# Attention-output transpose moved to spare columns of PSUM bank 4, its evacuation moved from ScalarE to VectorE, and an early Gelu_apprx_tanh activation added

A Trainium2 kernel in raw Bass, reviewed for correctness before it was run.

## The reference

~~~python
import numpy as np
import jax
import jax.numpy as jnp
def _softmax(x, axis=-1):
    return jax.nn.softmax(x, axis=axis)
def _gelu(x):
    return jax.nn.gelu(x, approximate=True)
def _silu(x):
    return jax.nn.silu(x)
def _sigmoid(x):
    return jax.nn.sigmoid(x)
def _layernorm(x, axis=-1, eps=1e-05):
    m = jnp.mean(x, axis=axis, keepdims=True)
    v = jnp.var(x, axis=axis, keepdims=True)
    return (x - m) / jnp.sqrt(v + eps)
def _scatter_add(tgt, idx, src, axis=0):
    return tgt.at[idx].add(src)
def _segment_sum(src, seg, n):
    return jax.ops.segment_sum(src, seg, n)
kernel_name = 'mk_lm_tower_d1_tok_ids256_r4_a9478b'
def setup_inputs(seed: int=0):
    np.random.seed(seed)
    _w = jnp.asarray
    def _rec_inputs():
        import jax
        import jax.numpy as jnp
        _rk = jax.random.key(seed)
        x = jax.random.randint(jax.random.fold_in(_rk, 1), (128, 128), 0, 100001, jnp.int32)
        return x
    x = _rec_inputs()
    def _L0_tok_setup():
        import jax, jax.numpy as jnp
        import numpy as np
        NUM_ITEMS = 25000
        D = 64
        FOURIER_DIM = 64
        VISIT_DIM = 24
        RESIDUAL_SCALE = 0.1
        LN_EPS = 1e-05
        def _layer_norm(x, gamma, beta):
            mu = jnp.mean(x, axis=-1, keepdims=True)
            var = jnp.mean(jnp.square(x - mu), axis=-1, keepdims=True)
            return (x - mu) * jax.lax.rsqrt(var + LN_EPS) * gamma + beta
        key = jax.random.key(seed)
        ks = jax.random.split(key, 12)
        item_ids = jax.random.randint(ks[0], (128, 512), 0, NUM_ITEMS + 1)
        emb_table = 0.02 * jax.random.normal(ks[1], (NUM_ITEMS + 1, D), dtype=jnp.float32)
        emb_table = emb_table.at[0].set(0.0)
        geo_table = jax.random.normal(ks[2], (NUM_ITEMS + 1, FOURIER_DIM), dtype=jnp.float32)
        visit_table = jax.random.uniform(ks[3], (NUM_ITEMS + 1, VISIT_DIM), dtype=jnp.float32)
        def xavier(k, fan_in, fan_out):
            lim = np.sqrt(6.0 / (fan_in + fan_out))
            return jax.random.uniform(k, (fan_in, fan_out), jnp.float32, -lim, lim)
        w_item = xavier(ks[4], D, D)
        b_item = jnp.zeros((D,), jnp.float32)
        w_geo = xavier(ks[5], FOURIER_DIM, D)
        b_geo = jnp.zeros((D,), jnp.float32)
        w_visit = xavier(ks[6], VISIT_DIM, D)
        b_visit = jnp.zeros((D,), jnp.float32)
        w_fuse = xavier(ks[7], 3 * D, D)
        b_fuse = jnp.zeros((D,), jnp.float32)
        ln_gamma = jnp.ones((D,), jnp.float32)
        ln_beta = jnp.zeros((D,), jnp.float32)
        return dict(item_ids=item_ids, emb_table=emb_table, geo_table=geo_table, visit_table=visit_table, w_item=w_item, b_item=b_item, w_geo=w_geo, b_geo=b_geo, w_visit=w_visit, b_visit=b_visit, w_fuse=w_fuse, b_fuse=b_fuse, ln_gamma=ln_gamma, ln_beta=ln_beta)
    _L0_tok_all = _L0_tok_setup()
    _L0_tok_in = {k: v for k, v in _L0_tok_all.items() if k in ('emb_table', 'geo_table', 'visit_table', 'w_item', 'b_item', 'w_geo', 'b_geo', 'w_visit', 'b_visit', 'w_fuse', 'b_fuse', 'ln_gamma', 'ln_beta')}
    del _L0_tok_all
    def _L0_attn_setup():
        import jax, jax.numpy as jnp
        import numpy as np
        DIM = 64
        HEADS = 4
        HEAD_DIM = DIM // HEADS
        SCALE = HEAD_DIM ** (-0.5)
        key = jax.random.key(seed)
        ks = jax.random.split(key, 9)
        B, N, C = (2, 1024, DIM)
        x = jax.random.normal(ks[0], (B, N, C), dtype=jnp.float32)
        lim = np.sqrt(6.0 / (C + C)).astype(np.float32)
        def w(k):
            return jax.random.uniform(k, (C, C), dtype=jnp.float32, minval=-lim, maxval=lim)
        return {'x': x, 'Wq': w(ks[1]), 'bq': jnp.zeros((C,), jnp.float32), 'Wk': w(ks[2]), 'bk': jnp.zeros((C,), jnp.float32), 'Wv': w(ks[3]), 'bv': jnp.zeros((C,), jnp.float32), 'Wo': w(ks[4]), 'bo': jnp.zeros((C,), jnp.float32)}
    _L0_attn_all = _L0_attn_setup()
    _L0_attn_in = {k: v for k, v in _L0_attn_all.items() if k in ('Wq', 'bq', 'Wk', 'bk', 'Wv', 'bv', 'Wo', 'bo')}
    del _L0_attn_all
    def _L0_ffn_setup():
        import jax, jax.numpy as jnp
        import numpy as np
        B, S, D = (8, 1024, 64)
        H = 4 * D
        CAPACITY = 0.5
        key = jax.random.key(seed)
        ks = jax.random.split(key, 6)
        x = jax.random.normal(ks[0], (B, S, D), dtype=jnp.float32)
        attention_mask = jnp.zeros((B, 1, 1, S), dtype=jnp.float32)
        wr = jax.random.normal(ks[1], (D, 1), dtype=jnp.float32) * 0.02
        br = jnp.zeros((1,), dtype=jnp.float32)
        w1 = jax.random.normal(ks[2], (D, H), dtype=jnp.float32) * 0.02
        b1 = jnp.zeros((H,), dtype=jnp.float32)
        w2 = jax.random.normal(ks[3], (H, D), dtype=jnp.float32) * 0.02
        b2 = jnp.zeros((D,), dtype=jnp.float32)
        return {'x': x, 'attention_mask': attention_mask, 'wr': wr, 'br': br, 'w1': w1, 'b1': b1, 'w2': w2, 'b2': b2}
    _L0_ffn_all = _L0_ffn_setup()
    _L0_ffn_in = {k: v for k, v in _L0_ffn_all.items() if k in ('attention_mask', 'wr', 'br', 'w1', 'b1', 'w2', 'b2')}
    del _L0_ffn_all
    return {'x': x, 'L0_tok_emb_table': _L0_tok_in['emb_table'], 'L0_tok_geo_table': _L0_tok_in['geo_table'], 'L0_tok_visit_table': _L0_tok_in['visit_table'], 'L0_tok_w_item': _L0_tok_in['w_item'], 'L0_tok_b_item': _L0_tok_in['b_item'], 'L0_tok_w_geo': _L0_tok_in['w_geo'], 'L0_tok_b_geo': _L0_tok_in['b_geo'], 'L0_tok_w_visit': _L0_tok_in['w_visit'], 'L0_tok_b_visit': _L0_tok_in['b_visit'], 'L0_tok_w_fuse': _L0_tok_in['w_fuse'], 'L0_tok_b_fuse': _L0_tok_in['b_fuse'], 'L0_tok_ln_gamma': _L0_tok_in['ln_gamma'], 'L0_tok_ln_beta': _L0_tok_in['ln_beta'], 'L0_attn_Wq': _L0_attn_in['Wq'], 'L0_attn_bq': _L0_attn_in['bq'], 'L0_attn_Wk': _L0_attn_in['Wk'], 'L0_attn_bk': _L0_attn_in['bk'], 'L0_attn_Wv': _L0_attn_in['Wv'], 'L0_attn_bv': _L0_attn_in['bv'], 'L0_attn_Wo': _L0_attn_in['Wo'], 'L0_attn_bo': _L0_attn_in['bo'], 'L0_ffn_attention_mask': _L0_ffn_in['attention_mask'], 'L0_ffn_wr': _L0_ffn_in['wr'], 'L0_ffn_br': _L0_ffn_in['br'], 'L0_ffn_w1': _L0_ffn_in['w1'], 'L0_ffn_b1': _L0_ffn_in['b1'], 'L0_ffn_w2': _L0_ffn_in['w2'], 'L0_ffn_b2': _L0_ffn_in['b2']}
def reference(x, L0_tok_emb_table, L0_tok_geo_table, L0_tok_visit_table, L0_tok_w_item, L0_tok_b_item, L0_tok_w_geo, L0_tok_b_geo, L0_tok_w_visit, L0_tok_b_visit, L0_tok_w_fuse, L0_tok_b_fuse, L0_tok_ln_gamma, L0_tok_ln_beta, L0_attn_Wq, L0_attn_bq, L0_attn_Wk, L0_attn_bk, L0_attn_Wv, L0_attn_bv, L0_attn_Wo, L0_attn_bo, L0_ffn_attention_mask, L0_ffn_wr, L0_ffn_br, L0_ffn_w1, L0_ffn_b1, L0_ffn_w2, L0_ffn_b2):
    import jax
    import jax.numpy as jnp
    def _L0_tok_ref(item_ids, emb_table, geo_table, visit_table, w_item, b_item, w_geo, b_geo, w_visit, b_visit, w_fuse, b_fuse, ln_gamma, ln_beta):
        import jax, jax.numpy as jnp
        import numpy as np
        NUM_ITEMS = 25000
        D = 64
        FOURIER_DIM = 64
        VISIT_DIM = 24
        RESIDUAL_SCALE = 0.1
        LN_EPS = 1e-05
        def _layer_norm(x, gamma, beta):
            mu = jnp.mean(x, axis=-1, keepdims=True)
            var = jnp.mean(jnp.square(x - mu), axis=-1, keepdims=True)
            return (x - mu) * jax.lax.rsqrt(var + LN_EPS) * gamma + beta
        gelu = lambda x: jax.nn.gelu(x, approximate=False)
        safe_ids = jnp.clip(item_ids, 0, emb_table.shape[0] - 1)
        item_emb = emb_table[safe_ids]
        fourier_feat = geo_table[safe_ids]
        visit_feat = visit_table[safe_ids]
        item_h = gelu(item_emb @ w_item + b_item)
        geo_h = gelu(fourier_feat @ w_geo + b_geo)
        visit_h = gelu(visit_feat @ w_visit + b_visit)
        cat = jnp.concatenate([item_h, geo_h, visit_h], axis=-1)
        fused = _layer_norm(gelu(cat @ w_fuse + b_fuse), ln_gamma, ln_beta)
        valid_mask = (item_ids != 0)[..., None].astype(fused.dtype)
        fused = fused * valid_mask
        return item_emb + RESIDUAL_SCALE * fused
    def _L0_attn_ref(x, Wq, bq, Wk, bk, Wv, bv, Wo, bo):
        import jax, jax.numpy as jnp
        import numpy as np
        DIM = 64
        HEADS = 4
        HEAD_DIM = DIM // HEADS
        SCALE = HEAD_DIM ** (-0.5)
        B, N, C = x.shape
        x = jnp.clip(x, -10000.0, 10000.0)
        def heads(t):
            return t.reshape(B, N, HEADS, HEAD_DIM).transpose(0, 2, 1, 3)
        q = heads((x @ Wq.T + bq).astype(jnp.float32))
        k = heads((x @ Wk.T + bk).astype(jnp.float32))
        v = heads((x @ Wv.T + bv).astype(jnp.float32))
        attn = jnp.einsum('bhnd,bhmd->bhnm', q, k) * SCALE
        attn = jax.nn.softmax(attn, axis=-1)
        out = jnp.einsum('bhnm,bhmd->bhnd', attn, v)
        out = out.transpose(0, 2, 1, 3).reshape(B, N, C)
        out = out.astype(jnp.bfloat16).astype(jnp.float32)
        return out @ Wo.T + bo
    def _L0_ffn_ref(x, attention_mask, wr, br, w1, b1, w2, b2):
        import jax, jax.numpy as jnp
        import numpy as np
        B, S, D = (8, 1024, 64)
        H = 4 * D
        CAPACITY = 0.5
        b, s, d = x.shape
        weights = (jnp.einsum('bsd,do->bso', x, wr) + br)[..., 0]
        k = max(1, int(CAPACITY * s))
        kk = k - 1 if k > 1 else 1
        _, idx = jax.lax.top_k(weights, k)
        sel_idx = idx[:, :kk]
        sel = jnp.take_along_axis(x, sel_idx[:, :, None], axis=1)
        h = jax.nn.gelu(jnp.einsum('bkd,dh->bkh', sel, w1) + b1)
        y = jnp.einsum('bkh,hd->bkd', h, w2) + b2
        w_sel = jnp.take_along_axis(weights, sel_idx, axis=1)
        y = y * w_sel[..., None]
        batch_idx = jnp.arange(b)[:, None]
        processed = jnp.zeros_like(x).at[batch_idx, sel_idx].set(y)
        return processed + x
    h = _L0_tok_ref(x, L0_tok_emb_table, L0_tok_geo_table, L0_tok_visit_table, L0_tok_w_item, L0_tok_b_item, L0_tok_w_geo, L0_tok_b_geo, L0_tok_w_visit, L0_tok_b_visit, L0_tok_w_fuse, L0_tok_b_fuse, L0_tok_ln_gamma, L0_tok_ln_beta)
    h = h + _L0_attn_ref(_layernorm(h, axis=-1), L0_attn_Wq, L0_attn_bq, L0_attn_Wk, L0_attn_bk, L0_attn_Wv, L0_attn_bv, L0_attn_Wo, L0_attn_bo)
    h = h + _L0_ffn_ref(_layernorm(h, axis=-1), L0_ffn_attention_mask, L0_ffn_wr, L0_ffn_br, L0_ffn_w1, L0_ffn_b1, L0_ffn_w2, L0_ffn_b2)
    return h
_drawn_inputs = setup_inputs
def setup_inputs(seed=0):
    import zlib
    import numpy as np
    out = dict(_drawn_inputs(seed))
    spreads = {'L0_tok_b_item': (0.0, 0.1),
     'L0_tok_b_geo': (0.0, 0.1),
     'L0_tok_b_visit': (0.0, 0.1),
     'L0_tok_b_fuse': (0.0, 0.1),
     'L0_tok_ln_gamma': (1.0, 0.2),
     'L0_tok_ln_beta': (0.0, 0.1),
     'L0_attn_bq': (0.0, 0.652),
     'L0_attn_bk': (0.0, 0.8),
     'L0_attn_bv': (0.0, 0.1),
     'L0_attn_bo': (0.0, 0.1),
     'L0_ffn_b1': (0.0, 0.8),
     'L0_ffn_b2': (0.0, 0.8)}
    factors = {'L0_tok_w_item': 2.709, 'L0_ffn_wr': 8.0, 'L0_ffn_w1': 8.0, 'L0_ffn_w2': 8.0}
    for name, (base, spread) in spreads.items():
        noise = np.random.default_rng([zlib.crc32(name.encode()), seed]).standard_normal(out[name].shape)
        drawn = base * np.exp(spread * noise) if base else spread * noise
        out[name] = jnp.asarray(drawn.astype(out[name].dtype))
    for name, factor in factors.items():
        out[name] = (out[name] * factor).astype(out[name].dtype)
    return out
~~~

## The kernel before

This version passed the check below.

Parts that the change does not touch are left out, as marked.

~~~python
from contextlib import ExitStack
import concourse.bass as bass
from concourse import mybir
F32 = mybir.dt.float32
F32R = mybir.dt.float32r
BF16 = mybir.dt.bfloat16
I32 = mybir.dt.int32
ALU = mybir.AluOpType
ACT = mybir.ActivationFunctionType
AX = mybir.AxisListType.X
P = 128
D = 64
VD = 24
FEAT = 2 * D + VD
HEADS = 4
HD = D // HEADS
VC = 32
HID = 4 * D
GB = 4
NG = P // GB
GT = GB * P
ROW = P // HEADS
KEEP = P // 2 - 1
LN_EPS = 1e-5
SCALE = HD ** -0.5
LOWEST = -3.0e38
FIRST = 4
TAIL = P - GB * 4
PARTS = ((0, TAIL), (TAIL, P))
DVE_SUMS = ((0, 16), (16, 8), (24, 16), (40, 8), (48, 8), (56, 8), (TAIL, 8), (P - GB, GB))
POOL_SUMS = ((64, 8), (72, 8), (80, 8), (88, 8), (96, 8), (104, 8), (TAIL + 8, 4))
ACT_SCALES = (2, 5)
STORES = "DPDDPDDPPPDPDPD"
SPLIT_ROUNDS = 4
_COLS = [
# ... lines 36 to 38 left out
    ("gamma", D), ("beta", D), ("bv", D), ("b2", D), ("wr", D), ("br", 1),
    ("b_ig", 1), ("b_vi", 1), ("b_fu", 1), ("b_q", 1), ("b_k", 1), ("b_1", 2),
]
COL, _at = {}, 0
# ... lines 43 to 45 left out
PACKED = _at
def build(nc, ids, table, packed, out):
    with ExitStack() as ctx:
        def sb(name, shape, dt=F32):
            return ctx.enter_context(nc.sbuf_tensor(name, shape, dt))
        def sem(name):
            return ctx.enter_context(nc.semaphore(name))
# ... lines 53 to 64 left out
        R = sb("R", [P, P, D])
        Y = sb("Y", [P, P, D])
        W = sb("W", [P, P])
        idx = [sb(f"idx{p}", [P, GB], I32) for p in range(2)]
        G = [sb(f"G{p}", [P, GB, FEAT]) for p in range(2)]
        gv = sb("gv", [P, GB, VD])
        ig_in = sb("ig_in", [P, GT])
        vi_in = sb("vi_in", [P, P])
        cat = sb("cat", [P, GT])
        catv = sb("catv", [P, 2 * P])
        fused = sb("fused", [P, 2 * P])
        st1, st2, st3 = (sb(f"st{n}", [P, GB, 6]) for n in (1, 2, 3))
        mv1, mv2, mv3 = (sb(f"mv{n}", [P, GB, 2]) for n in (1, 2, 3))
        ve1, ve2, ve3 = (sb(f"ve{n}", [P, GB]) for n in (1, 2, 3))
        rs1, rs2, rs3 = (sb(f"rs{n}", [P, GB]) for n in (1, 2, 3))
        rm1 = sb("rm1", [P, GB])
        minus_half = sb("minus_half", [P, GB])
        t1 = sb("t1", [P, GB, D])
        u = sb("u", [P, GB, D])
        u0 = sb("u0", [P, GB, D])
        x2 = sb("x2", [P, GB, D])
        x2t = sb("x2t", [P, 2 * P])
        q_s = [sb(f"q_s{p}", [P, GT]) for p in range(2)]
        k_s = [sb(f"k_s{p}", [P, GT]) for p in range(2)]
        V = [sb(f"V{p}", [P, GB, HEADS, VC]) for p in range(2)]
        neg_max = sb("neg_max", [P, P])
        max_t = sb("max_t", [GB * HEADS, P])
        prob = sb("prob", [P, GB, HEADS, P])
        pv_t = sb("pv_t", [P, GT])
        rsum = sb("rsum", [P, GB, HEADS])
        o = sb("o", [P, GB, P], BF16)
        o_t = sb("o_t", [P, GT], BF16)
        x3 = sb("x3", [P, GB, D])
        x3t = sb("x3t", [P, 2 * P])
        xw = sb("xw", [P, GB, D])
        hid = sb("hid", [P, 2, GT])
        wt_rank = sb("wt_rank", [P, P])
        left = sb("left", [P, P])
        top = sb("top", [P, 8])
        over = sb("over", [P, P])
        equal = sb("equal", [P, P])
        order = sb("order", [P, P])
        room = sb("room", [P, 1])
        coef_t = sb("coef_t", [P, P])
        coef = sb("coef", [P, P])
        psum = ctx.enter_context(nc.psum_tensor("psum", [P, 8, 512], F32))
        bank = [psum[:, n, :] for n in range(8)]
        ids_in = sem("ids_in")
        consts_in = sem("consts_in")
        consts_ready = sem("consts_ready")
        zeros_ready = sem("zeros_ready")
        ids_ready = sem("ids_ready")
        gathered = [sem(f"gathered{p}") for p in range(2)]
        S = {n: sem(n) for n in (
            "idx_ready", "gv_ready", "gt_ready", "vt_ready", "gt_out", "vt_out", "ig_ready",
            "vi_ready",
            "cat_ready", "catv_ready", "fu_ready", "fused_ready", "ft_ready",
            "st1_ready", "mv1_ready", "ve1_ready", "rs1_ready", "rm1_ready", "t1_ready",
            "u0_ready", "u_ready", "h1_ready", "st2_ready", "mv2_ready",
            "ve2_ready", "rs2_ready", "x2_ready",
            "xt_ready", "x2t_ready", "q_ready", "k_ready", "v_ready",
            "qs_ready", "ks_ready", "v_out",
            "s_ready", "max_ready", "mt_ready", "max_t_ready", "max_row_in", "st_ready",
            "prob_ready", "pv_ready", "pvt_out", "pb_ready", "rsum_ready", "o_ready", "ot_ready", "o_t_ready", "wo_ready",
            "h2_ready", "st3_ready", "mv3_ready", "ve3_ready", "rs3_ready", "x3_ready",
            "xw_ready", "w_ready", "r_ready", "x3t_ready", "x3t_out", "f1_ready",
# ... lines 131 to 139 left out
        def wait(eng, name, per, g, k=None, alone=False):
# ... lines 141 to 146 left out
            eng.wait_ge(S[name], g * per + k)
            if alone and type(g) is not int:
                eng.sem_inc(passed, 1)
        def ends(eng, name, per, g, k=None, alone=False):
            if type(g) is int:
                wait(eng, name, per, g, k, alone)
        def on(g):
            return type(g) is not int or 0 <= g < NG
        def of(tile, g):
            return tile[:, bass.ds(g * GB, GB)]
        def pipeline(eng, step, ahead=2):
# ... lines 158 to 163 left out
            for i in range(FIRST + 2 * turns, NG + 2):
                step(i, i % 2, i // 2)
        def late(i):
            return type(i) is int and i >= NG
        def ffn_bank(d):
            return 1 if late(d + 1) else 6
        Q_BANKS, K_BANKS = (3, 4), (1, 2)
        def two_banks(banks, part=0):
# ... lines 172 to 178 left out
        def wo_bank(e):
            return bank[3] if late(e + 1) else bank[6]
        block = ctx.enter_context(nc.Block())
        @block.sync
# ... lines 183 to 208 left out
        def _(pool):
# ... lines 210 to 259 left out
            def step(i, odd, half):
# ... lines 261 to 273 left out
                    pool.tensor_tensor(of(R, d), of(R, d), x3[:, :, :], ALU.add
                                       ).then_inc(S["r_ready"], 1)
                if on(nxt):
                    visit(nxt, 1 - odd, half + 1 + odd)
                    base(nxt, 1 - odd)
                if on(a):
                    rstd(ve2, rs2, "ve2_ready", "rs2_ready", a)
                if type(i) is int and i >= NG - 1:
                    pool.wait_ge(coef_ready, 1)
                    wait(pool, "y_ready", 1, TAIL // GB - 1)
                    last = len(POOL_SUMS) - 1
                    for n in (range(2, last) if i > NG else (i - NG + 1,)):
                        add_routed(n)
            pipeline(pool, step, ahead=3)
            pool.wait_ge(coef_ready, 2)
            wait(pool, "y_ready", 1, NG - 2)
            add_routed(len(POOL_SUMS) - 1)
        @block.scalar
        def _(act):
            def scale_routed(n):
                act.wait_ge(coef_ready, 1)
                wait(act, "y_ready", 1, TAIL // GB - 1)
                first, count = DVE_SUMS[n]
                for q in range(first, first + count):
                    last = act.activation(Y[:, q, :], Y[:, q, :], ACT.Copy, scale=coef[:, q:q + 1])
                last.then_inc(act_scaled, 1)
            act.wait_ge(consts_ready, 1)
            act.wait_ge(zeros_ready, 3)
            def attention_out(e):
                wait(act, "ot_ready", 1, e)
                ends(act, "wo_ready", 1, e - 1)
                act.activation(o_t[:, :], bank[5][:, 0:GT // 2].bitcast(BF16), ACT.Copy
                               ).then_inc(S["o_t_ready"], 1)
            def step(i, odd, half):
                a, b, c, e, d = i + 2, i + 1, i, i - 1, i - 2
                if on(a):
                    wait(act, "gt_ready", 1, a)
                    act.activation(ig_in[:, :], bank[4][:, :], ACT.Copy).then_inc(S["gt_out"], 1)
                    wait(act, "vt_ready", 1, a)
                    act.activation(vi_in[0:GB * VD, :], bank[5][0:GB * VD, 0:P], ACT.Copy
                                   ).then_inc(S["vt_out"], 1)
                    wait(act, "ig_ready", 1, a)
                    act.activation(cat[:, :], bank[6][:, :], ACT.Gelu, bias=w["b_ig"]
                                   ).then_inc(S["cat_ready"], 1)
                    wait(act, "vi_ready", 1, a)
                    act.activation(catv[:, :], bank[7][:, 0:2 * P], ACT.Gelu, bias=w["b_vi"]
                                   ).then_inc(S["catv_ready"], 1)
                if on(e):
                    wait(act, "pv_ready", 1, e)
                    act.activation(pv_t[:, :], bank[5][:, :], ACT.Copy
                                   ).then_inc(S["pvt_out"], 1)
                if on(a):
                    wait(act, "fu_ready", 1, a)
                    ends(act, "ft_ready", 1, a - 1)
                    act.activation(fused[:, :], bank[6][:, 0:2 * P], ACT.Gelu, bias=w["b_fu"]
                                   ).then_inc(S["fused_ready"], 1)
                if on(b):
                    wait(act, "xt_ready", 1, b)
                    ends(act, "v_ready", 1, b - 1)
                    act.activation(x2t[:, :], bank[4][:, 0:2 * P], ACT.Copy).then_inc(S["x2t_ready"], 1)
                if on(c):
                    wait(act, "mt_ready", 1, c)
                    ends(act, "max_row_in", 16, c - 1)
                    act.activation(max_t[:, :], bank[0][0:GB * HEADS, 0:P], ACT.Copy
                                   ).then_inc(S["max_t_ready"], 1)
                if on(b):
                    wait(act, "q_ready", 2, b)
                    ends(act, "st_ready", HEADS, b - 2)
                    act.activation(by_row(q_s[1 - odd][:, :]), two_banks(Q_BANKS),
                                   ACT.Identity, bias=w["b_q"]).then_inc(S["qs_ready"], 1)
                if late(i):
                    scale_routed(ACT_SCALES[i - NG])
                if on(d):
                    wait(act, "x3t_ready", 1, d)
                    act.activation(x3t[:, :], bank[ffn_bank(d) + 1][:, 0:2 * P], ACT.Copy
                                   ).then_inc(S["x3t_out"], 1)
                if on(e) and late(i):
                    attention_out(e)
                if on(d):
                    ends(act, "f2_ready", 1, d - 1)
                    for m in range(2):
                        wait(act, "f1_ready", 4, d)
                        act.activation(by_row(hid[:, m, :]), two_banks((ffn_bank(d), ffn_bank(d) + 1), m),
                                       ACT.Gelu_apprx_tanh, bias=w["b_1"][:, m:m + 1]
                                       ).then_inc(S["hid_ready"], 1)
                for h in range(HEADS):
                    if on(c):
                        ends(act, "pv_ready", 1, c - 1)
                        wait(act, "st_ready", HEADS, c, h + 1)
                        act.activation(prob[:, :, h, :],
                                       bank[h].rearrange("p (b q) -> p b q", b=GB),
                                       ACT.Exp, scale=SCALE).then_inc(S["prob_ready"], 1)
                    if h == 0 and on(e) and not late(i):
                        attention_out(e)
            pipeline(act, step)
        @block.vector
        def _(dve):
            dve.wait_ge(ids_in, 16)
            dve.tensor_scalar(idx_all[:, :], ids_sb[:, :], 0, 25000, ALU.max, ALU.min
                              ).then_inc(ids_ready, 1)
            dve.tensor_scalar(valid[:, :], ids_sb[:, :], 0, None, ALU.not_equal
                              ).then_inc(ids_ready, 1)
            dve.wait_ge(ids_ready, 2)
            dve.tensor_copy(idx[0][:, :], of(idx_all, 0)).then_inc(S["idx_ready"], 1)
            dve.memset(ones[:, :], 1.0)
            dve.wait_ge(consts_in, 16)
            dve.tensor_copy(wo_part[:, 0, :], w["w_o"])
            dve.tensor_copy(ident_bf[:, :], ident)
            dve.tensor_scalar(g_tenth[:, :], w["gamma"], 0.1, None, ALU.mult)
            dve.tensor_scalar(b_tenth[:, :], w["beta"], 0.1, None, ALU.mult
                              ).then_inc(vector_step, 1)
            dve.wait_ge(vector_step, 1)
            dve.tensor_tensor(wo_rest[:, 0, :], w["w_o"], wo_part[:, 0, :], ALU.subtract
                              ).then_inc(vector_step, 1)
            dve.wait_ge(vector_step, 2)
            dve.tensor_copy(wo_part[:, 1, :], wo_rest[:, 0, :]).then_inc(vector_step, 1)
            dve.wait_ge(vector_step, 3)
            dve.tensor_tensor(wo_rest[:, 1, :], wo_rest[:, 0, :], wo_part[:, 1, :], ALU.subtract
                              ).then_inc(vector_step, 1)
            dve.wait_ge(vector_step, 4)
            dve.tensor_copy(wo_part[:, 2, :], wo_rest[:, 1, :]).then_inc(consts_ready, 1)
            setup_steps = 4
# ... lines 396 to 479 left out
            def step(i, odd, half):
# ... lines 481 to 484 left out
                if on(d):
                    wait(dve, "wo_ready", 1, d)
                    dve.tensor_tensor(of(R, d), of(R, d),
                                      wo_bank(d)[:, 0:GB * D].rearrange("p (b d) -> p b d", b=GB),
# ... lines 489 to 498 left out
                if on(c):
                    maxima(c, (1,))
                if type(i) is int and i == NG - 2:
                    take_weights(0)
                if on(b):
                    wait(dve, "rs2_ready", 1, b)
                    ends(dve, "xt_ready", 1, b - 1)
                    normalize(x2, kept(b), mv2, rs2, "x2_ready", b)
                if on(c):
                    maxima(c, (2, 3))
                if late(i):
                    add_routed(1 if i == NG else 4)
                if on(d):
                    wait(dve, "rs3_ready", 1, d)
                    ends(dve, "r_ready", 1, d - 1)
                    ends(dve, "x3t_ready", 1, d - 1)
                    normalize(x3, kept(d), mv3, rs3, "x3_ready", d)
                if on(e):
                    pv = bank[5][:, :].rearrange("p (b h d) -> p b h d", b=GB, h=HEADS)
                    wait(dve, "pb_ready", 1, e)
                    dve.reciprocal(rsum[:, :, :], pv[:, :, :, HD]).then_inc(S["rsum_ready"], 1)
                    wait(dve, "rsum_ready", 1, e)
                    ends(dve, "ot_ready", 1, e - 1)
                    dve.tensor_tensor(
                        o[:, :, 0:D].rearrange("p b (h d) -> p b h d", h=HEADS), pv[:, :, :, 0:HD],
                        rsum[:, :, :].unsqueeze(3).to_broadcast([P, GB, HEADS, HD]), ALU.mult
                    ).then_inc(S["o_ready"], 1)
                if on(b):
                    wait(dve, "k_ready", 2, b)
                    ends(dve, "st_ready", HEADS, b - 2)
                    dve.tensor_scalar(by_row(k_s[1 - odd][:, :]), two_banks(K_BANKS), w["b_k"],
                                      None, ALU.add).then_inc(S["ks_ready"], 1)
                if on(a):
                    wait(dve, "ft_ready", 1, a, alone=True)
                    stats(lambda s: ft[:, s, :], st1, "st1_ready", a)
                if on(a):
                    moments(st1, mv1, ve1, "st1_ready", "mv1_ready", "ve1_ready", a)
                    for s in range(GB):
                        last = dve.scalar_tensor_tensor(t1[:, s, :], ft[:, s, :], mv1[:, s, 0:1],
                                                        g_tenth[:, :], ALU.subtract, ALU.mult)
                    last.then_inc(S["t1_ready"], 1)
                if on(b):
                    wait(dve, "v_ready", 1, b)
                    ends(dve, "pv_ready", 1, b - 2)
                    dve.tensor_tensor(
                        V[1 - odd][:, :, :, 0:HD],
                        bank[4][:, 0:GB * D].rearrange("p (b h d) -> p b h d", b=GB, h=HEADS),
                        w["bv"].rearrange("p (h d) -> p h d", h=HEADS).unsqueeze(1).to_broadcast(
                            [P, GB, HEADS, HD]), ALU.add).then_inc(S["v_out"], 1)
                if on(a):
                    wait(dve, "t1_ready", 1, a, alone=True)
                    ends(dve, "u_ready", 1, a)
                    wait(dve, "rs1_ready", 1, a, alone=True)
                    dve.tensor_tensor(rm1[:, :], rs1[:, :], of(valid, a), ALU.mult
                                      ).then_inc(S["rm1_ready"], 1)
                    wait(dve, "rm1_ready", 1, a, alone=True)
                    for s in range(GB):
                        last = dve.scalar_tensor_tensor(kept(a)(s), t1[:, s, :], rm1[:, s:s + 1],
                                                        u[:, s, :], ALU.mult, ALU.add)
                    last.then_inc(S["h1_ready"], 1)
                if on(a):
                    wait(dve, "h1_ready", 1, a, alone=True)
                    stats(kept(a), st2, "st2_ready", a)
                if on(d):
                    wait(dve, "xw_ready", 1, d)
                    dve.tensor_reduce(of(W, d), xw[:, :, :], AX, ALU.add
                                      ).then_inc(S["w_ready"], 1)
                if type(i) is int and i == NG - 2:
                    rounds(0, 0, SPLIT_ROUNDS)
                if type(i) is int and i == NG - 1:
                    rounds(0, SPLIT_ROUNDS, KEEP // 8)
                    select(0)
                if type(i) is int and i == NG - 1:
                    take_coef(0)
                    wait(dve, "r_ready", 1, TAIL // GB - 1)
                    add_routed(0)
                if on(d) and not late(i):
                    ffn_out(d)
                if type(i) is int and i == NG:
                    add_routed(2)
                    add_routed(3)
            pipeline(dve, step, ahead=3)
            take_weights(1)
            rounds(1, 0, KEEP // 8)
            select(1)
            ffn_out(NG - 2)
            add_routed(5)
            take_coef(1)
            wait(dve, "r_ready", 1, NG - 1)
            add_routed(6)
            ffn_out(NG - 1)
            wait(dve, "y_ready", 1, NG - 1)
            add_routed(7)
        @block.tensor
        def _(pe):
            pe.wait_ge(consts_ready, 1)
            pe.wait_ge(zeros_ready, 3)
            mm = nc.tensor.matmul
            def attention_t(e):
                ends(pe, "o_ready", 1, e)
                wait(pe, "t1_ready", 1, e + 3)
                for s in range(GB):
                    last = mm(bank[5][:, s * P // 2:(s + 1) * P // 2].bitcast(BF16),
                              o[:, s, :], ident_bf[:, :], start=True, stop=True,
                              is_transpose=True)
                last.then_inc(S["ot_ready"], 1)
            def project(e):
                wait(pe, "o_t_ready", 1, e)
                if late(e + 1):
                    ends(pe, "prob_ready", GB, e)
                else:
                    ends(pe, "hid_ready", 2, e - 1)
                for s in range(GB):
                    for n in range(3):
                        last = mm(wo_bank(e)[:, s * D:(s + 1) * D],
                                  o_t[0:D + 1, s * P:(s + 1) * P], wo_part[0:D + 1, n, :],
                                  start=(n == 0), stop=(n == 2))
                last.then_inc(S["wo_ready"], 1)
            def ffn_second(d):
                wait(pe, "hid_ready", 2, d)
                for s in range(GB):
                    for m in range(2):
                        last = mm(bank[ffn_bank(d) + 1][:, s * D:(s + 1) * D],
                                  hid[:, m, slot(s)[0]], w["w_2"][:, m * D:(m + 1) * D],
                                  start=(m == 0), stop=(m == 1))
                last.then_inc(S["f2_ready"], 1)
            def weights_t(part):
                first, end = PARTS[part]
                wait(pe, "w_ready", 1, end // GB - 1)
                wait(pe, "v_out", 1, NG - 2 + part)
                mm(bank[4 * (1 - part)][0:end - first, 0:P], W[:, first:end], ident,
                   start=True, stop=True, is_transpose=True).then_inc(wT_ready, 1)
            def coefficients(part):
                rows = slice(0, PARTS[part][1] - PARTS[part][0])
                pe.wait_ge(coefT_ready, part + 1)
                mm(bank[4][:, rows], coef_t[rows, :], ident[rows, rows],
                   start=True, stop=True, is_transpose=True).then_inc(cT_ready, 1)
            def values(odd):
                for s in range(GB):
                    for h in range(HEADS):
                        last = mm(bank[5][h * VC:(h + 1) * VC, s * P:(s + 1) * P],
                                  V[1 - odd][:, s, h, :], prob[:, slot(s)[1], h, :],
                                  start=True, stop=True, tile_position=(0, h * VC))
                last.then_inc(S["pv_ready"], 1)
            def values_back(e):
                wait(pe, "pvt_out", 1, e)
                for s in range(GB):
                    last = mm(bank[5][:, s * P:(s + 1) * P], pv_t[:, s * P:(s + 1) * P], ident,
                              start=True, stop=True, is_transpose=True)
                last.then_inc(S["pb_ready"], 1)
            def scores_t(odd, at):
                tok = slice(at * P, (at + 1) * P)
                for h in range(HEADS):
                    rows = slice(ROW * h, ROW * h + ROW)
                    last = mm(bank[h][:, tok], k_s[odd][rows, tok], q_s[odd][rows, tok],
                              start=True, stop=True, tile_position=(ROW * h, 0))
                    if at == GB - 1:
                        last.then_inc(S["st_ready"], 1)
            def step(i, odd, half):
                a, b, c, e, d = i + 2, i + 1, i, i - 1, i - 2
                if type(i) is int and i == NG - 2:
                    weights_t(0)
                if type(i) is int and i == NG + 1:
                    weights_t(1)
                if on(a):
                    pe.wait_ge(gathered[odd], (half + 1) * 64 + 64)
                    wait(pe, "v_out", 1, a - 2)
                    for s in range(GB):
                        last = mm(bank[4][:, s * P:(s + 1) * P], G[odd][:, s, 0:2 * D], ident,
                                  start=True, stop=True, is_transpose=True)
                    last.then_inc(S["gt_ready"], 1)
                if on(a):
                    wait(pe, "gv_ready", 1, a)
                    ends(pe, "t1_ready", 1, a - 1)
                    wait(pe, "o_t_ready", 1, a - 4)
                    mm(bank[5][0:GB * VD, 0:P], gv[:, :, :].rearrange("p b d -> p (b d)"), ident,
                       start=True, stop=True, is_transpose=True).then_inc(S["vt_ready"], 1)
                if on(c):
                    wait(pe, "ks_ready", 1, c)
                    wait(pe, "qs_ready", 1, c)
                    wait(pe, "prob_ready", HEADS, c - 1)
                    for at in range(GB):
                        tok = slice(at * P, (at + 1) * P)
                        for h in range(HEADS):
                            rows = slice(ROW * h, ROW * h + ROW)
                            last = mm(bank[h][:, tok], q_s[odd][rows, tok], k_s[odd][rows, tok],
                                      start=True, stop=True, tile_position=(ROW * h, 0))
                            if at == GB - 1:
                                last.then_inc(S["s_ready"], 1)
                if on(a):
                    wait(pe, "gt_out", 1, a)
                    wait(pe, "h2_ready", 1, a - 4)
                    mm(bank[6][:, :], w["w_ig"], ig_in[:, :], start=True, stop=True
                       ).then_inc(S["ig_ready"], 1)
                if on(a):
                    wait(pe, "vt_out", 1, a)
                    ends(pe, "y_ready", 1, a - 5)
                    for n in range(2):
                        last = mm(bank[7][:, n * P:(n + 1) * P],
                                  w["w_vi"][0:GB * VD, n * P:(n + 1) * P], vi_in[0:GB * VD, :],
                                  start=True, stop=True)
                    last.then_inc(S["vi_ready"], 1)
                if on(e):
                    ends(pe, "prob_ready", GB, e)
                    ends(pe, "v_out", 1, e)
                    wait(pe, "vt_out", 1, e + 3)
                    values(odd)
                if on(a):
                    wait(pe, "catv_ready", 1, a)
                    mm(bank[6][:, 0:2 * P], w["w_fv"], catv[:, :], start=True, stop=False)
                    for n, wf in enumerate(("w_fe", "w_fo")):
                        last = mm(bank[6][:, 0:2 * P], w[wf],
                                  cat[:, :].rearrange("p (r s q) -> p s r q", r=2, s=2)[:, n],
                                  start=False, stop=(n == 1))
                    last.then_inc(S["fu_ready"], 1)
                if on(b):
                    wait(pe, "x2_ready", 1, b)
                    ends(pe, "gt_out", 1, b + 1)
                    for j in range(2):
                        last = mm(bank[4][:, j * P:(j + 1) * P],
                                  x2[:, 2 * j:2 * j + 2, :].rearrange("p r d -> p (r d)"),
                                  ident, start=True, stop=True, is_transpose=True)
                    last.then_inc(S["xt_ready"], 1)
                if on(e):
                    values_back(e)
                if on(c):
                    wait(pe, "max_ready", GB, c)
                    mm(bank[0][:, 0:P], neg_max[:, :], ident, start=True, stop=True,
                       is_transpose=True).then_inc(S["mt_ready"], 1)
                if on(b):
                    wait(pe, "x2t_ready", 1, b)
                    ends(pe, "max_ready", GB, b - 1)
                    for r in range(2):
                        rows = slice(r * D, r * D + D)
                        mm(bank[Q_BANKS[r]][:, 0:2 * P], w["w_q"][rows, :], x2t[rows, :],
                           start=True, stop=True, tile_position=(r * D, 0)
                           ).then_inc(S["q_ready"], 1)
                    for r in range(2):
                        rows = slice(r * D, r * D + D)
                        mm(bank[K_BANKS[r]][:, 0:2 * P], w["w_k"][rows, :], x2t[rows, :],
                           start=True, stop=True, tile_position=(r * D, 0)
                           ).then_inc(S["k_ready"], 1)
                if on(d):
                    wait(pe, "x3_ready", 1, d)
                    ends(pe, "catv_ready", 1, d + 4)
                    for j in range(2):
                        last = mm(bank[ffn_bank(d) + 1][:, j * P:(j + 1) * P],
                                  x3[:, 2 * j:2 * j + 2, :].rearrange("p r d -> p (r d)"),
                                  ident, start=True, stop=True, is_transpose=True)
                    last.then_inc(S["x3t_ready"], 1)
                if on(e) and late(i):
                    attention_t(e)
                    project(e)
                if type(i) is int and i == NG + 1:
                    ffn_second(NG - 2)
                if on(a):
                    wait(pe, "fused_ready", 1, a)
                    wait(pe, "o_ready", 1, a - 3)
                    for n in range(2):
                        last = mm(bank[5][:, n * P:(n + 1) * P], fused[:, n * P:(n + 1) * P],
                                  ident, start=True, stop=True, is_transpose=True)
                    last.then_inc(S["ft_ready"], 1)
                if on(d):
                    wait(pe, "x3t_out", 1, d)
                    ends(pe, "fused_ready", 1, d + 4)
                    for m in range(2):
                        for r in range(2):
                            rows = slice(r * D, r * D + D)
                            mm(bank[ffn_bank(d) + r][:, m * 2 * P:(m + 1) * 2 * P],
                               w["w_1"][rows, m * P:(m + 1) * P], x3t[rows, :],
                               start=True, stop=True, tile_position=(r * D, 0)
                               ).then_inc(S["f1_ready"], 1)
                if on(b):
                    wait(pe, "qs_ready", 1, b)
                    for j in range(2):
                        last = mm(bank[4][:, j * P:(j + 1) * P], x2t[:, j * P:(j + 1) * P],
                                  w["w_v"], start=True, stop=True)
                    last.then_inc(S["v_ready"], 1)
                if on(c):
                    wait(pe, "max_row_in", 16, c)
                    wait(pe, "qs_ready", 1, c + 1)
                    wait(pe, "ks_ready", 1, c + 1)
                    for at in range(GB):
                        if at == GB - 1 and type(c) is int and c == NG - 1:
                            coefficients(0)
                        scores_t(odd, at)
                if on(e) and not late(i):
                    attention_t(e)
                if on(d) and not late(i):
                    ffn_second(d)
                if on(e) and not late(i):
                    project(e)
            pipeline(pe, step)
            coefficients(1)
            ffn_second(NG - 1)
def kernel(x, L0_tok_emb_table, L0_tok_geo_table, L0_tok_visit_table, L0_tok_w_item,
           L0_tok_b_item, L0_tok_w_geo, L0_tok_b_geo, L0_tok_w_visit, L0_tok_b_visit,
           L0_tok_w_fuse, L0_tok_b_fuse, L0_tok_ln_gamma, L0_tok_ln_beta, L0_attn_Wq, L0_attn_bq,
           L0_attn_Wk, L0_attn_bk, L0_attn_Wv, L0_attn_bv, L0_attn_Wo, L0_attn_bo,
           L0_ffn_attention_mask, L0_ffn_wr, L0_ffn_br, L0_ffn_w1, L0_ffn_b1, L0_ffn_w2,
           L0_ffn_b2):
    import numpy as np
    import concourse.bacc as bacc
    from concourse.bass_utils import run_bass_kernel_spmd
    c = {n: np.zeros((P, b - a), np.float32) for n, (a, b) in COL.items()}
    def per_head(wt):
        wide = np.zeros((wt.shape[0], HEADS, ROW), np.float32)
        wide[:, :, :HD] = wt.reshape(wt.shape[0], HEADS, HD)
        return wide.reshape(wt.shape[0], P)
    for n, src in (("w_q", L0_attn_Wq), ("w_k", L0_attn_Wk)):
        c[n][:D] = c[n][D:] = per_head(np.asarray(src).T)
    c["w_v"][:D, :D] = c["w_v"][D:, D:] = np.asarray(L0_attn_Wv).T
    c["w_1"][:D] = c["w_1"][D:] = np.asarray(L0_ffn_w1)
    c["w_ig"][:D, :D] = np.asarray(L0_tok_w_item)
    c["w_ig"][D:, D:] = np.asarray(L0_tok_w_geo)
    for s in range(GB):
# ... lines 815 to 826 left out
    for n, src in (("b_vi", L0_tok_b_visit), ("b_fu", L0_tok_b_fuse)):
        c[n][:D, 0] = c[n][D:, 0] = np.asarray(src)
    for n, src in (("b_q", L0_attn_bq), ("b_k", L0_attn_bk)):
        c[n][:, 0] = per_head(np.asarray(src).reshape(1, D))[0]
    c["b_1"][:, 0], c["b_1"][:, 1] = np.asarray(L0_ffn_b1)[:P], np.asarray(L0_ffn_b1)[P:]
# ... lines 832 to 839 left out
    args = [nc.dram_tensor(n, a.shape, mybir.dt.from_np(a.dtype), kind="ExternalInput").ap()
            for n, a in arrays.items()]
    out = nc.dram_tensor("out", (P, P, D), F32, kind="ExternalOutput").ap()
# ... lines 843 to 846 left out
~~~

## The change

The transposed attention output no longer queues for bank 5 behind the layer-norm statistics. It goes into the upper half of bank 4, which the Q and V projections leave free, so PE can issue it earlier in the step. VectorE copies it to `o_t`, which takes a copy off ScalarE's chain between the Exp and Gelu work. A one-element Gelu_apprx_tanh before the `x3t` copy brings in the activation table while ScalarE would otherwise be waiting.

~~~diff
--- before.py
+++ after.py
@@ -97,8 +97,9 @@
         x3 = sb("x3", [P, GB, D])
         x3t = sb("x3t", [P, 2 * P])
         xw = sb("xw", [P, GB, D])
         hid = sb("hid", [P, 2, GT])
+        loaded = sb("loaded", [1, 1])
         wt_rank = sb("wt_rank", [P, P])
         left = sb("left", [P, P])
         top = sb("top", [P, 8])
         over = sb("over", [P, P])
@@ -298,13 +299,8 @@
                     last = act.activation(Y[:, q, :], Y[:, q, :], ACT.Copy, scale=coef[:, q:q + 1])
                 last.then_inc(act_scaled, 1)
             act.wait_ge(consts_ready, 1)
             act.wait_ge(zeros_ready, 3)
-            def attention_out(e):
-                wait(act, "ot_ready", 1, e)
-                ends(act, "wo_ready", 1, e - 1)
-                act.activation(o_t[:, :], bank[5][:, 0:GT // 2].bitcast(BF16), ACT.Copy
-                               ).then_inc(S["o_t_ready"], 1)
             def step(i, odd, half):
                 a, b, c, e, d = i + 2, i + 1, i, i - 1, i - 2
                 if on(a):
                     wait(act, "gt_ready", 1, a)
@@ -343,13 +339,12 @@
                                    ACT.Identity, bias=w["b_q"]).then_inc(S["qs_ready"], 1)
                 if late(i):
                     scale_routed(ACT_SCALES[i - NG])
                 if on(d):
+                    act.activation(loaded[:, :], w["b_q"][0:1, :], ACT.Gelu_apprx_tanh)
                     wait(act, "x3t_ready", 1, d)
                     act.activation(x3t[:, :], bank[ffn_bank(d) + 1][:, 0:2 * P], ACT.Copy
                                    ).then_inc(S["x3t_out"], 1)
-                if on(e) and late(i):
-                    attention_out(e)
                 if on(d):
                     ends(act, "f2_ready", 1, d - 1)
                     for m in range(2):
                         wait(act, "f1_ready", 4, d)
@@ -362,10 +357,8 @@
                         wait(act, "st_ready", HEADS, c, h + 1)
                         act.activation(prob[:, :, h, :],
                                        bank[h].rearrange("p (b q) -> p b q", b=GB),
                                        ACT.Exp, scale=SCALE).then_inc(S["prob_ready"], 1)
-                    if h == 0 and on(e) and not late(i):
-                        attention_out(e)
             pipeline(act, step)
         @block.vector
         def _(dve):
             dve.wait_ge(ids_in, 16)
@@ -530,8 +523,12 @@
                                       None, ALU.add).then_inc(S["ks_ready"], 1)
                 if on(a):
                     wait(dve, "ft_ready", 1, a, alone=True)
                     stats(lambda s: ft[:, s, :], st1, "st1_ready", a)
+                if on(e):
+                    wait(dve, "ot_ready", 1, e)
+                    dve.tensor_copy(o_t[:, :], bank[4][:, 2 * P:4 * P].bitcast(BF16)
+                                    ).then_inc(S["o_t_ready"], 1)
                 if on(a):
                     moments(st1, mv1, ve1, "st1_ready", "mv1_ready", "ve1_ready", a)
                     for s in range(GB):
                         last = dve.scalar_tensor_tensor(t1[:, s, :], ft[:, s, :], mv1[:, s, 0:1],
@@ -594,12 +591,12 @@
             pe.wait_ge(consts_ready, 1)
             pe.wait_ge(zeros_ready, 3)
             mm = nc.tensor.matmul
             def attention_t(e):
-                ends(pe, "o_ready", 1, e)
-                wait(pe, "t1_ready", 1, e + 3)
+                wait(pe, "o_ready", 1, e)
+                ends(pe, "gt_out", 1, e + 3)
                 for s in range(GB):
-                    last = mm(bank[5][:, s * P // 2:(s + 1) * P // 2].bitcast(BF16),
+                    last = mm(bank[4][:, 2 * P + s * D:2 * P + (s + 1) * D].bitcast(BF16),
                               o[:, s, :], ident_bf[:, :], start=True, stop=True,
                               is_transpose=True)
                 last.then_inc(S["ot_ready"], 1)
             def project(e):
@@ -669,9 +666,8 @@
                     last.then_inc(S["gt_ready"], 1)
                 if on(a):
                     wait(pe, "gv_ready", 1, a)
                     ends(pe, "t1_ready", 1, a - 1)
-                    wait(pe, "o_t_ready", 1, a - 4)
                     mm(bank[5][0:GB * VD, 0:P], gv[:, :, :].rearrange("p b d -> p (b d)"), ident,
                        start=True, stop=True, is_transpose=True).then_inc(S["vt_ready"], 1)
                 if on(c):
                     wait(pe, "ks_ready", 1, c)
@@ -745,10 +741,11 @@
                         last = mm(bank[ffn_bank(d) + 1][:, j * P:(j + 1) * P],
                                   x3[:, 2 * j:2 * j + 2, :].rearrange("p r d -> p (r d)"),
                                   ident, start=True, stop=True, is_transpose=True)
                     last.then_inc(S["x3t_ready"], 1)
+                if on(e):
+                    attention_t(e)
                 if on(e) and late(i):
-                    attention_t(e)
                     project(e)
                 if type(i) is int and i == NG + 1:
                     ffn_second(NG - 2)
                 if on(a):
@@ -781,10 +778,8 @@
                     for at in range(GB):
                         if at == GB - 1 and type(c) is int and c == NG - 1:
                             coefficients(0)
                         scores_t(odd, at)
-                if on(e) and not late(i):
-                    attention_t(e)
                 if on(d) and not late(i):
                     ffn_second(d)
                 if on(e) and not late(i):
                     project(e)
~~~

## The check

The check is the build for the chip, then a run in the instruction-level simulator with its race detector on. The run must end, and the outputs must be finite and agree with the reference within bounds. The ways it can end:

A. it passes
B. a data race: two accesses to the same memory (SBUF, PSUM or DRAM) that nothing orders, a PSUM bank conflict among them
C. a semaphore race: a wait that different increments can meet, or an increment or clear that is not ordered with a wait and can change what the wait sees
D. deadlock or hang: instructions wait on each other for ever, whether the build finds the cycle, the simulator stops, or the run times out
E. NaN or inf turns up in an output or on the way
F. wrong values: finite, but they differ from the reference by more than the check allows
G. a read of memory that was never written or still holds another tile's data, or an access out of bounds
H. the build refuses the kernel: no space, an operand or instruction that the hardware rules do not allow, or a check of the builder such as low-precision accumulation
I. the chip stops the program with an error

## The review, before the run

Bank 4 carries the most risk, because it now holds one more live value.

**Bank 4, PE order in step i.**
- `gt(a)` fills the whole bank and `xt(b)` writes columns 0:256.
- `q(b)` for r=1 writes columns 0:256, since `Q_BANKS` is `(3, 4)`.
- `attention_t(e)` then writes 256:512, and `v(b)` writes 0:256.
- The readers are ACT (`ig_in`, `x2t`, `q_s`) and DVE (`o_t`, then V).

By address, every overlapping pair is ordered:
- The next step's `gt` waits for `v_out` of a-2. On DVE that increment follows the `o_t` copy of the same trip.
- `gt_out` of e+3 is implied in the loop by PE's `catv_ready` wait.
- `weights_t(0)` and `coefficients` wait on DVE increments that come after the earlier bank 4 reads.

By bank, two pairs are not ordered:

1. **ACT reads `q_s` while PE writes the transpose.** ACT reads `two_banks(Q_BANKS)` after `q_ready`. PE goes from q and k to `x3t(d)` and then `attention_t(e)`. In the loop the waits on that path are `x3_ready` and `wait(pe, "o_ready", 1, e)`, both from DVE. DVE reaches o(e) through `pb_ready`, which PE raised before q. It needs nothing from ACT's `qs(b)`. PE first waits for `qs_ready` at `v(b)`, after the transpose.

2. **DVE reads `o_t` while PE writes V.** DVE waits for `ft_ready(a)`, runs its stats, and then reads `bank[4][:, 2 * P:4 * P]`. After the transpose PE runs `ft(a)`, `f1(d)` and `v(b)`. Those wait on `fused_ready`, an old `o_ready`, `x3t_out` and `qs_ready`. None of them depends on the `o_t` copy. `o_t_ready` is first awaited in `project(e)`, which follows `v(b)` in normal steps.

Both pairs cover all 128 partitions, so quadrants do not separate them. Columns 0:256 and 256:512 lie in the same 2 KiB bank. The Trainium skill's PSUM page says that two engines in one bank and quadrant collide even at different columns. The pairs already exist at i=1 (e=0, b=2) and recur whenever b and e are both active.

The previous version serialised per bank: in bank 5 the transpose waited for `t1_ready` rather than use free columns.

**Bank 5: safe.** Removing `o_t_ready` before `vt` is harmless, because ACT no longer reads the attention transpose there. The reads of `ft` finish before `v_out(b)` in DVE order, and `gt` waits for that before `vt`. At i=NG-2, `weights_t(0)` waits for `v_out(NG-2)`, which follows the last t1.

**SBUF `o_t` and `o`: safe.** DVE waits for `wo_ready` of d=e-1 at the top of its step, so `project(e-1)` has read `o_t` before it is overwritten. The new `ot_ready` wait also protects the next write of `o`.

**Counts and deadlock: safe.** `ot_ready` and `o_t_ready` still rise once per group, 32 in all. PE issues the transpose before `ft(a)`, and DVE waits for `ft_ready` before `ot_ready`, so there is no cycle. In step NG, DVE reaches the copy before PE's `project` needs it.

**Shape and dtype: safe.** Four slices of 64 fp32 words give 4×128 bf16, which matches `o_t` at 512. Starts are word-aligned, the transpose writes bf16 as before, and the DVE copy is exact. No accumulation group is open in bank 4 at that point.

**`loaded`: safe.** It is one element of `b_q`, read after `consts_ready`. Only ACT writes it, and successive writes are separated through `x3t_out` and `f1_ready`. Nobody reads it.

The place that deserves the least trust is bank 4 between `q(b)` and `v(b)`. The change passes only if the detector compares column addresses and ignores banks.

Chances: A 0.21, B 0.70, C 0.01, D 0.02, E 0.01, F 0.02, G 0.01, H 0.01, I 0.01.

Forecast: B.

## The result

The version failed with a data race.

~~~text
PsumBankConflict: PSUM bank conflict (core 0): Activation READ(psum) and the earlier PE WRITE(psum) both use PSUM bank 4, partitions 0-31, and nothing orders them: the earlier instruction is PE instruction #146 and engine Activation is only synchronized with PE instructions through #140. Two engines may not access one 2048-byte PSUM bank within the same 32-partition quadrant at the same time, reads included and whether or not their bytes overlap (here partitions 0-127 on PE and 0-127 on Activation): the bank is one single-ported RAM per partition and the hardware does not arbitrate. On trn2 the NEFF runs to completion and NRT reports TRAINIUM_NC_ERROR_TYPE_PSUM_COLLISION (NRT_EXEC_COMPLETED_WITH_ERR, code 1004), a colliding read can return corrupted data and a colliding Activation or DVE write is mostly dropped; measured for every pairing of a PE write, an Activation read or write and a DVE read or write in one block, clean across quadrants and across banks. Order the two with a semaphore wait, or put them on different banks. (neuron-cc's scheduler fences such pairs, in a pass concourse does not run; Tile serializes the accesses to each PSUM bank.)
Prior Instruction I-2442 :  PE Matmult out=[dt.bfloat16@psum_set+4992:[[8192, 128], [1, 128]]] in=[dt.bfloat16@ident_bf_set:[[128, 128], [1, 128]], dt.bfloat16@o_set+384:[[512, 128], [1, 128]]] start_tensor_calc=True stop_tensor_calc=True is_transpose=True tile_size=(128, 128) tile_position=(0, 0)  update:S[ot_ready]++1
Current Instruction I-641 : ACT Activation wait:S[st_ready]>=4 out=[dt.float32@q_s0_set:[[512, 128], [1, 512]]] in=[dt.float32@psum_set+1536:[[4096, 128], [512, 2], [1, 256]], dt.float32@wt_set+2052:[[2056, 128], [1, 1]], 1, 0] func=ActivationFunctionType.Identity  update:S[qs_ready]++1
~~~

## The repair

A later version passed the same check. Against the failing version:

~~~diff
--- before.py
+++ after.py
@@ -520,19 +520,19 @@
                     wait(dve, "k_ready", 2, b)
                     ends(dve, "st_ready", HEADS, b - 2)
                     dve.tensor_scalar(by_row(k_s[1 - odd][:, :]), two_banks(K_BANKS), w["b_k"],
                                       None, ALU.add).then_inc(S["ks_ready"], 1)
                 if on(a):
                     wait(dve, "ft_ready", 1, a, alone=True)
                     stats(lambda s: ft[:, s, :], st1, "st1_ready", a)
                 if on(e):
                     wait(dve, "ot_ready", 1, e)
-                    dve.tensor_copy(o_t[:, :], bank[4][:, 2 * P:4 * P].bitcast(BF16)
+                    dve.tensor_copy(o_t[:, :], bank[0][:, 0:2 * P].bitcast(BF16)
                                     ).then_inc(S["o_t_ready"], 1)
                 if on(a):
                     moments(st1, mv1, ve1, "st1_ready", "mv1_ready", "ve1_ready", a)
                     for s in range(GB):
                         last = dve.scalar_tensor_tensor(t1[:, s, :], ft[:, s, :], mv1[:, s, 0:1],
                                                         g_tenth[:, :], ALU.subtract, ALU.mult)
                     last.then_inc(S["t1_ready"], 1)
                 if on(b):
                     wait(dve, "v_ready", 1, b)
@@ -587,21 +587,21 @@
             wait(dve, "y_ready", 1, NG - 1)
             add_routed(7)
         @block.tensor
         def _(pe):
             pe.wait_ge(consts_ready, 1)
             pe.wait_ge(zeros_ready, 3)
             mm = nc.tensor.matmul
             def attention_t(e):
                 wait(pe, "o_ready", 1, e)
-                ends(pe, "gt_out", 1, e + 3)
+                wait(pe, "max_t_ready", 1, e + 1)
                 for s in range(GB):
-                    last = mm(bank[4][:, 2 * P + s * D:2 * P + (s + 1) * D].bitcast(BF16),
+                    last = mm(bank[0][:, s * D:(s + 1) * D].bitcast(BF16),
                               o[:, s, :], ident_bf[:, :], start=True, stop=True,
                               is_transpose=True)
                 last.then_inc(S["ot_ready"], 1)
             def project(e):
                 wait(pe, "o_t_ready", 1, e)
                 if late(e + 1):
                     ends(pe, "prob_ready", GB, e)
                 else:
                     ends(pe, "hid_ready", 2, e - 1)
@@ -767,18 +767,19 @@
                                ).then_inc(S["f1_ready"], 1)
                 if on(b):
                     wait(pe, "qs_ready", 1, b)
                     for j in range(2):
                         last = mm(bank[4][:, j * P:(j + 1) * P], x2t[:, j * P:(j + 1) * P],
                                   w["w_v"], start=True, stop=True)
                     last.then_inc(S["v_ready"], 1)
                 if on(c):
                     wait(pe, "max_row_in", 16, c)
+                    wait(pe, "o_t_ready", 1, c - 1)
                     wait(pe, "qs_ready", 1, c + 1)
                     wait(pe, "ks_ready", 1, c + 1)
                     for at in range(GB):
                         if at == GB - 1 and type(c) is int and c == NG - 1:
                             coefficients(0)
                         scores_t(odd, at)
                 if on(d) and not late(i):
                     ffn_second(d)
                 if on(e) and not late(i):
~~~

## Which parts matter

Each of these was run through the same check:

- only the part of the repair at lines 529 to 529 (from `dve.tensor_copy(o_t[:, :], bank[4][:, 2 * P:4 * P].bitcast(BF16)`) of the failing version: failed with a data race, as before
- only the part of the repair at lines 596 to 598 (from `ends(pe, "gt_out", 1, e + 3)`) of the failing version: failed with a data race ("PsumBankConflict: PSUM bank conflict (core 0): DVE READ(psum) and the earlier PE WRITE(psum) both use PSUM bank 4, partitions 0-31, and nothing orders them: the earlier instruction is PE instruction #150 and engine DVE is only synchronized with PE instructions through #148. Two engines may not access one 2048-byte PSUM bank within the same 32-partition quadrant at the same time, reads included and whether or not their bytes overlap (here partitions 0-127 on PE and 0-127 on DVE): the bank is one single-ported RAM per partition and the hardware does not ar")
- only the part of the repair at lines 776 to 776 (from `wait(pe, "qs_ready", 1, c + 1)`) of the failing version: failed with a data race, as before
- the repair without its part at lines 529 to 529 (from `dve.tensor_copy(o_t[:, :], bank[4][:, 2 * P:4 * P].bitcast(BF16)`) of the failing version: failed with a data race ("PsumBankConflict: PSUM bank conflict (core 0): DVE READ(psum) and the earlier PE WRITE(psum) both use PSUM bank 4, partitions 0-31, and nothing orders them: the earlier instruction is PE instruction #150 and engine DVE is only synchronized with PE instructions through #148. Two engines may not access one 2048-byte PSUM bank within the same 32-partition quadrant at the same time, reads included and whether or not their bytes overlap (here partitions 0-127 on PE and 0-127 on DVE): the bank is one single-ported RAM per partition and the hardware does not ar")
- the repair without its part at lines 596 to 598 (from `ends(pe, "gt_out", 1, e + 3)`) of the failing version: failed with a data race, as before
- the repair without its part at lines 776 to 776 (from `wait(pe, "qs_ready", 1, c + 1)`) of the failing version: failed with a data race ("PsumBankConflict: PSUM bank conflict (core 0): PE WRITE(psum) and the earlier DVE READ(psum) both use PSUM bank 0, partitions 0-31, and nothing orders them: the earlier instruction is DVE instruction #129 and engine PE is only synchronized with DVE instructions through #124. Two engines may not access one 2048-byte PSUM bank within the same 32-partition quadrant at the same time, reads included and whether or not their bytes overlap (here partitions 0-127 on DVE and 0-127 on PE): the bank is one single-ported RAM per partition and the hardware does not a")

## Why

The change puts `attention_t(e)` into columns 256:512 of bank 4 and issues it on PE between the Q/K projections and the V projection. Those columns are free, but the bank is still in use. ACT reads columns 0:256 of banks 3 and 4 to form `q_s` (`two_banks(Q_BANKS)`, with `Q_BANKS` starting as `(3, 4)`).

The tool's message can be decoded:
- The PE output is at bf16 offset 4992, which is fp32 word 2496 = 4·512 + 256 + 192. That is bank 4, slice s=3. The input `o_set+384` is also s=3.
- The ACT input starts at word 1536 = 3·512, two runs of 256 columns, 512 apart: banks 3 and 4.
- ACT's `S[st_ready]>=4` comes from `ends(act, "st_ready", HEADS, b - 2)`. With the default count taken as four, b−2 = 0, so b=2, i=1, e=0. `q_s[1 - odd]` is then `q_s[0]`, as printed.

The PE numbers agree if matmuls alone are counted. ACT waits for both Q matmuls, the second being #140. K is #141 and #142, d is off at i=1, and the four transposes are #143 to #146.

PE reaches the transposes through `wait(pe, "o_ready", 1, e)`. DVE can raise that without ACT's Q read. PE first awaits `qs_ready` of b just before the V matmuls, after the transposes. So nothing orders the write and the read, and one bank in the same quadrant is a conflict even at disjoint columns.

A second pair lies on the same bank: DVE's `o_t` copy against `v(b)`. DVE has waited for `ft_ready` (#148 in this count), and the V matmuls are #149 and #150. Two partial repairs that move the transposes to bank 0 but leave the copy on bank 4 report exactly "DVE READ" against #150, synchronised through #148. In the failing version itself the run stopped at the first pair. By the printed code ACT's `q_s` read and DVE's `o_t` read of bank 4 are unordered too, and the tool's rule has "reads included"; no run reported that pair.

The repair moves the value to bank 0, which lies idle between ACT's `max_t` copy and `scores_t`, and closes both ends:
- Lines 596 to 598 move the write and add `wait(pe, "max_t_ready", 1, e + 1)`. In a normal step e+1 = c, so ACT has read bank 0 first. Without this part the run fails as before.
- Line 529 moves the DVE read. Without it the conflict with the V projection remains.
- Line 776 adds `wait(pe, "o_t_ready", 1, c - 1)` before `scores_t`, because c−1 = e and `scores_t` writes bank 0. Without it PE's write conflicts with DVE's read in bank 0.

Either code move alone, or the wait alone, also fails, so all three parts are needed. Together they cure the fault: bank 4 loses the extra value, and the value's life in bank 0 is bounded by real semaphore waits.

The `loaded` activation, the move of the copy from ACT to DVE and the dropped `o_t_ready` wait before `vt` all stay in the passing version. They are not the cause.

The runs do not separate the bank move from the `max_t_ready` wait. By the printed code the wait is needed, since nothing else PE awaits before the transpose follows ACT's `max_t` copy (not run). Keeping bank 4 with a `qs_ready` wait for b before the transposes and an `o_t_ready` wait for e before `v(b)` would order both pairs by the code (not run). Neither its effect on time nor that of the repair is shown.

## On a chip

Yes: the Trainium skill's PSUM page reports that a TensorE write and a ScalarE or VectorE read of one bank and quadrant collide on trn2 even at disjoint columns, ending with status 1004, and that colliding readers mostly get wrong data. Here that would put `q_s` or `o_t` at risk whenever the two accesses overlap in time. How often they would overlap on silicon is not shown.

## The review in hindsight

The review's forecast was right, and it named both bank 4 pairs that the runs reported. It did not list the read against read of ACT's `q_s` and DVE's `o_t`, which the printed code also leaves unordered. The deciding step was to list bank 4's users in PE order, then judge "by bank" after "by address". It followed PE from the Q matmuls to the transposes, and noted that PE "first waits for `qs_ready` at `v(b)`, after the transpose."

The tool reported its first pair, at the trip it gave (i=1, e=0, b=2). Its second pair appeared in the runs of partial repairs that move the transposes to bank 0 but leave the DVE copy on bank 4. Its checks of bank 5, of the semaphore counts and of `loaded` are consistent with the passing version, which keeps those lines.

The "old `o_ready`" it lists before `ft(a)` is, since a−3 = e, the value that the transposes have already awaited. That increment precedes the `o_t` copy, so it does not order the copy with `v(b)`.

## What to carry to other kernels

When a value moves into spare columns of a PSUM bank, list every engine that touches that bank during the value's life, not only those that touch its columns. For each two accesses by different engines to the same quadrants, two reads included, find the wait that orders them, both before the new write and after its last read. Moving the value to an idle bank still needs both ends closed: here the repair without the wait before the bank's next writer still failed.
